# A change to a kernel

A Trainium2 kernel in raw Bass. Each change is traced through the code before it is run; then its result is given, and at the end why.

## The inputs

From the reference program:

~~~python
kernel_name = 'mk_gps_d1_gnn_r8_2c2545'
~~~

The reference program's inputs, by name, type and shape:

~~~text
x: float32 [6250, 256]
src: int32 [106250]
dst: int32 [106250]
L0_gnn_W0_0: float32 [256, 512]
L0_gnn_b0_0: float32 [512]
L0_gnn_W1_0: float32 [256, 512]
L0_gnn_b1_0: float32 [512]
L0_gnn_W0_1: float32 [512, 256]
L0_gnn_b0_1: float32 [256]
L0_gnn_W1_1: float32 [512, 256]
L0_gnn_b1_1: float32 [256]
L0_mix_Wq: float32 [256, 256]
L0_mix_bq: float32 [256]
L0_mix_Wk: float32 [256, 256]
L0_mix_bk: float32 [256]
L0_mix_Wv: float32 [256, 256]
L0_mix_bv: float32 [256]
L0_mix_Wfc: float32 [256, 256]
L0_mix_bfc: float32 [256]
L0_ffn_Wg: float32 [256, 8]
L0_ffn_bg: float32 [8]
L0_ffn_bias: float32 [8]
L0_ffn_W1: float32 [8, 256, 512]
L0_ffn_b1: float32 [8, 512]
L0_ffn_W2: float32 [8, 512, 256]
L0_ffn_b2: float32 [8, 256]
~~~

## The kernel

This version passes the check below. Parts that the changes do not touch are left out, as marked.

~~~python
import concourse.bass as bass
from concourse import mybir
from contextlib import ExitStack
F32, F16, I32 = mybir.dt.float32, mybir.dt.float16, mybir.dt.int32
U32, BF16 = mybir.dt.uint32, mybir.dt.bfloat16
ALU, ACT, AX = mybir.AluOpType, mybir.ActivationFunctionType, mybir.AxisListType
RADD = bass.bass_isa.ReduceOp.add
P = 128
N, D, F, EXPERTS, HEADS = 6250, 256, 512, 8, 8
EDGES = 106250
T = -(-N // P)
LAST = N - (T - 1) * P
E = 832
EP = E + 8
G = 8
GROUPS = E // G
# ... lines 17 to 21 left out
SLOTS = TRASH + P * EP
TC = T + 3
QB = 4
Q = TC // QB
LEAD = 3
S = 2048.0
W = 7
# ... lines 29 to 31 left out
def gps_layer(nc, io):
    ctx = ExitStack()
    with ctx:
        ctx.enter_context(nc.allow_non_contiguous_dma(reason="bias columns"))
        def sb(name, shape, dt=F32):
            return ctx.enter_context(nc.sbuf_tensor(name, shape, dt))
        def sem(name):
            return ctx.enter_context(nc.semaphore(name))
        slots_dram = nc.dram_tensor("slots_dram", [SLOTS, 1], I32).ap()
        feat_dram = nc.dram_tensor("feat_dram", [(T + 1) * P, 2 * D], F16).ap()
        sum_dram = nc.dram_tensor("sum_dram", [(T + 2) * P, 2 * D], F32).ap()
# ... lines 43 to 49 stand in the diff
        R3i = R3[:, :].bitcast(I32)
        R3h = R3[:, :].bitcast(F16)
        def words(i):
            return slice(i * EP, (i + 1) * EP)
# ... lines 54 to 60 stand in the diff
        inval = R3[:, words(10)]
        half0 = 11 * EP * 2
        fTi, fTj, fHi, fLo = (R3h[:, half0 + i * EP:half0 + (i + 1) * EP] for i in range(4))
# ... lines 64 to 71 left out
        ident = sb("ident", [P, P])
        zeros16 = sb("zeros16", [P, P], F16)
        neg4 = sb("neg4", [P, 4, P], F16)
        ones = sb("ones", [P, P])
        epsc = sb("epsc", [P, 1])
# ... lines 77 to 81 left out
        zb = sb("zb", [P, D])
        Ms = sb("Ms", [P, 2, D])
        deg = sb("deg", [P, T])
# ... lines 85 to 91 stand in the diff
        iscA = sb("iscA", [P, EXPERTS])
        csA = sb("csA", [P, EXPERTS])
        b1A = sb("b1A", [P, EXPERTS * 4])
# ... lines 95 to 102 stand in the diff
        big = sb("big", [P, BIG])
        bigh = big[:, :].bitcast(F16)
        bigi = big[:, :].bitcast(I32)
        def BB(q):
            return q % 4 if q < 12 else 4
        def blocks(q):
            return QB if q < Q - 1 else 2
        def Y4(i):
            return 4 + (i % 3 if i < 6 else 3)
        banks = [ctx.enter_context(nc.psum_tensor(f"bank{i}", [P, 512], F32)) for i in range(8)]
# ... lines 113 to 116 left out
            def f32(self, *shape):
                n = 1
                for s in shape:
                    n *= s
                ap = big[:, self.at:self.at + n]
                self.at += n
                assert self.at <= BIG, self.at
                return ap
# ... lines 125 to 140 left out
        sp1 = Space()
        OHi = [sp1.f16(T * G).rearrange("p (m g) -> p m g", g=G) for _ in range(2)]
        OHj = [sp1.f16(T * G).rearrange("p (m g) -> p m g", g=G) for _ in range(2)]
        at_L = sp1.at
        LHi = [sp1.f16(P * G).rearrange("p (m g) -> p m g", g=G) for _ in range(2)]
        LLo = [sp1.f16(P * G).rearrange("p (m g) -> p m g", g=G) for _ in range(2)]
        at_T = sp1.at
        OHiT = [sp1.f16(G * P) for _ in range(2)]
        sqs = big[:, at_T:at_T + 1024]
        Mm = [sp1.f16(G * P).rearrange("p (g e) -> p g e", g=G) for _ in range(2)]
        Tsn = [sp1.f16((G + 1) * T).rearrange("p (g j) -> p g j", j=T) for _ in range(2)]
        prod = sp1.f32(G * T).rearrange("p (g j) -> p g j", j=T)
        d1 = sp1.f32(G)
        rr = sp1.f32(G)
        ee = sp1.f32(G)
        bb = sp1.f32(G)
        pp = sp1.f32(G)
        ov = sp1.f32(G)
        tq = sp1.f32(G)
# ... lines 160 to 172 stand in the diff
        sp2 = Space(at_T + 1024)
        WfT, Rs = (sp2.f32(2 * D).rearrange("p (k n) -> p k n", k=2) for _ in range(2))
        bqc = sp1.f32(2)
        rows = sp1.f32(9 * D).rearrange("p (r n) -> p r n", r=9)
        BK, BV, BFC, B01, B11, SV, SK, ZB, SPARE = range(9)
        degT = sp1.f32(P)
# ... lines 179 to 184 left out
        OT = [sp3b.f16(P * QB).rearrange("p (m b) -> p m b", b=QB) for _ in range(Q)]
        OU = [sp3b.f16(P * QB).rearrange("p (m b) -> p m b", b=QB) for _ in range(Q)]
        Ab = [sp3b.f16(QB * P) for _ in range(Q)]
# ... lines 188 to 208 left out
        xT4 = [sp4.f32(W * D) for _ in range(2)]
# ... lines 210 to 229 left out
        lg, mx, comb, combs, c0 = (tiles8() for _ in range(5))
# ... lines 231 to 234 left out
        wslot = [R2[:, 8 * F * e:8 * F * (e + 1)] for e in range(6)]
# ... lines 236 to 238 left out
        def R3t(t, part):
            return R3h[:, t * 2 * D + part * D:t * 2 * D + (part + 1) * D] if isinstance(t, int) else \
                R3h[:, bass.ds(t * (2 * D) + part * D, D)]
        def w1(e, part, k):
            return wslot[e][:, part * 2 * F + k * F:part * 2 * F + (k + 1) * F]
# ... lines 244 to 255 stand in the diff
        s_tp = sem("s_tp")
        s_ot = sem("s_ot")
        s_eq = sem("s_eq")
        s_h = sem("s_h")
        s_m = sem("s_m")
        s_t = sem("s_t")
        s_r = sem("s_r")
        s_rk = sem("s_rk")
        s_pos = sem("s_pos")
        s_stage = sem("s_stage")
        s_sc = [sem("s_sc0"), sem("s_sc1")]
        s_stat = sem("s_stat")
        s_std = sem("s_std")
        s_xn = sem("s_xn")
        s_xhi = sem("s_xhi")
        s_xl = sem("s_xl")
        s_xlo = sem("s_xlo")
        s_xt = sem("s_xt")
        s_xtc = sem("s_xtc")
# ... lines 275 to 296 left out
        s_bl = [sem(f"s_bl{i}") for i in range(2)]
        s_ab = [sem(f"s_ab{i}") for i in range(2)]
        s_ap = [sem(f"s_ap{i}") for i in range(2)]
        s_ag = [sem(f"s_ag{i}") for i in range(2)]
        s_an = [sem(f"s_an{i}") for i in range(2)]
        s_at = sem("s_at")
        s_ac = sem("s_ac")
        s_xr = sem("s_xr")
# ... lines 305 to 311 stand in the diff
        s_sc2 = sem("s_sc2")
        s_hp = sem("s_hp")
        s_hr = sem("s_hr")
# ... lines 315 to 358 left out
        def _(sp):
            sp.wait_ge(s_blank, 1)
            for end, arr in (("src", eS), ("dst", eD)):
                v = io[end][0:(P - 1) * E].rearrange("(p c) -> p c", c=E)
                sp.dma_start(arr[0:112, 0:E], v[0:112, :]).then_inc(s_edges, 16)
                sp.dma_start(arr[112:127, 0:E], v[112:127, :]).then_inc(s_edges, 16)
                sp.dma_start(arr[127:128, 0:LASTE],
                             io[end][(P - 1) * E:EDGES].rearrange("(a n) -> a n", a=1)).then_inc(s_edges, 16)
# ... lines 367 to 372 stand in the diff
                sp.dma_start(dst, io[name].rearrange("(k p) n -> p k n", p=P)).then_inc(s_w, 16)
            for name, r in (("L0_mix_bk", BK), ("L0_mix_bv", BV), ("L0_mix_bfc", BFC),
                            ("L0_gnn_b0_1", B01), ("L0_gnn_b1_1", B11)):
                sp.dma_start(rows[0:1, r, :], io[name].rearrange("(a n) -> a n", a=1)).then_inc(s_w, 16)
# ... lines 377 to 408 stand in the diff
            with sp.Fori(1, T // W // 2) as k:
                for par in range(2):
                    sp.wait_ge(s_yp, k * (2 * W) + par * W)
# ... lines 412 to 418 left out
            sp.dma_start(graw, io["L0_ffn_Wg"].rearrange("(k p) n -> p k n", p=P)).then_inc(s_gl, 16)
            sp.dma_start(xres, io["x"][0:P, :]).then_inc(s_xr, 16)
            with sp.Fori(1, T - 1) as t:
                sp.wait_ge(s_xrf, t + 1)
                sp.dma_start(xres, io["x"][bass.ds(t * P, P), :]).then_inc(s_xr, 16)
                sp.dma_start(x2_dram[bass.ds(t * P - P, P), :], x2b).then_inc(s_x2, 16)
            sp.wait_ge(s_xrf, T)
            sp.dma_start(xres[0:LAST, :], io["x"][(T - 1) * P:N, :]).then_inc(s_xr, 16)
# ... lines 427 to 429 left out
            sp.wait_ge(s_ap[1], Q + T * Q)
# ... lines 431 to 435 left out
            for r, name in enumerate(("L0_ffn_bg", "L0_ffn_bias")):
                sp.dma_start(grows[0:1, r, :], io[name].rearrange("(a n) -> a n", a=1)).then_inc(s_wg, 16)
            sp.dma_start(b2s[0:EXPERTS, :], io["L0_ffn_b2"]).then_inc(s_st, 16)
# ... lines 439 to 449 left out
            sp.dma_start(io["out"][(T - 1) * P:N, :], acc[0:LAST, W - 1, :]).then_inc(s_o5, 16)
# ... lines 451 to 453 left out
        def _(pool):
# ... lines 455 to 463 left out
            nc.gpsimd.memset(ident[:, :], 0.0)
            nc.gpsimd.memset(ident16[:, :], 0.0)
            nc.gpsimd.memset(ones[:, :], 1.0)
            nc.gpsimd.memset(epsc[:, :], EPS)
# ... lines 468 to 470 left out
            for m in (ident, ident16):
# ... lines 472 to 476 left out
            nc.gpsimd.affine_select(out=hv, in_=hv, compare_op=ALU.is_ge, fill=0.0, base=0,
                                    pattern=[[P, 2], [-(D // HEADS), HEADS], [0, D // HEADS]], channel_multiplier=1)
            pool.drain()
# ... lines 480 to 504 stand in the diff
            pool.wait_ge(s_ends, 32)
            nc.gpsimd.memset(R3[:, :], 0.0).then_inc(s_r3, 1)
            def wait(s, n):
                pool.drain()
                pool.wait_ge(s, n)
                nc.gpsimd.tensor_tensor(pwait[:, 0:1], ones[:, 0:1], ones[:, 0:1], ALU.add)
            def overflow(L):
                pool.dma_start(feat_dram[0:T * P, :].rearrange("(t p) c -> p t c", p=P),
                               R2[:, :].rearrange("p (t c) -> p t c", t=T)).then_inc(s_of[L], 16)
                pool.dma_start(feat_dram[T * P:(T + 1) * P, :], zeros32[:, :].bitcast(F16)).then_inc(s_of[L], 16)
                for i in range(2):
                    pool.dma_start(sum_dram[:, i * D:(i + 1) * D].rearrange("(t p) c -> p t c", p=P),
                                   zeros32[:, :].rearrange("p (a c) -> p a c", a=1).to_broadcast([P, T + 2, D]))\
                        .then_inc(s_of[L], 16)
                wait(s_of[L], 64)
                with pool.Fori(0, E) as c:
                    for i in range(2):
# ... lines 522 to 526 left out
                        pool.indirect_dma_start(out=oX, out_offset=None, in_=feat_dram,
                                                in_offset=bass.IndirectOffsetOnAxis(ap=oa, axis=0)).then_inc(s_ox[L], 16)
                        pool.indirect_dma_start(out=oA, out_offset=None, in_=sum_dram,
                                                in_offset=bass.IndirectOffsetOnAxis(ap=ob, axis=0)).then_inc(s_oy[L], 16)
                        wait(s_o5v[L], m + 1)
                        pool.indirect_dma_start(out=sum_dram, out_offset=bass.IndirectOffsetOnAxis(ap=ow, axis=0),
                                                in_=oN, in_offset=None).then_inc(s_os[L], 16)
# ... lines 534 to 538 left out
            pool.wait_ge(s_xlo, 1 + T)
# ... lines 540 to 569 left out
        def _(dve):
# ... lines 571 to 575 left out
            v.memset(small[:, 0:1], 0.0).then_inc(s_t, 1)
            v.memset(small[:, 1:2], 0.0).then_inc(s_rk, 1)
            v.memset(small[:, 2:3], 0.0).then_inc(s_xtc, 1)
            v.memset(small[:, 3:4], 0.0).then_inc(s_ac, 1)
            v.memset(small[:, 4:5], 0.0).then_inc(s_an[0], 1)
            v.memset(small[:, 5:6], 0.0).then_inc(s_an[1], 1)
            v.memset(small[:, 6:7], 0.0).then_inc(s_zc, 3)
            v.memset(small[:, 7:8], 0.0).then_inc(s_xrf, 1)
            v.memset(small[:, 8:9], 0.0).then_inc(s_da, 4)
            v.memset(small[:, 9:10], 0.0).then_inc(s_us, 4)
            v.memset(small[:, 11:12], 0.0).then_inc(s_lr, 1)
# ... lines 587 to 606 left out
            v.tensor_scalar(rec, rec, 257.0, None, ALU.add)
            dve.drain()
            dve.wait_ge(s_const, 1)
            def onehots(par, g):
                dve.wait_ge(s_r, g + 1)
                for out, key, pat, m in ((OHi, fTi, iota49, T), (OHj, fTj, iota49, T),
                                         (LHi, fHi, iota128, P), (LLo, fLo, iota128, P)):
                    kb = key[:, bass.ds(g * G, G)].rearrange("p (a b) -> p a b", a=1).to_broadcast([P, m, G])
                    last = v.tensor_tensor(out[par], pat[:, :, :], kb, ALU.is_equal)
                last.then_inc(s_oh, 1)
            def counts(par, g):
                dve.wait_ge(s_h, g + 1)
                v.tensor_copy(Tsn[par][0:T, 0, :], Tsn[1 - par][0:T, G, :])
                t0 = Tsn[1 - par][0:T, G, :].rearrange("p (a j) -> p a j", a=1).to_broadcast([T, G, T])
# ... lines 621 to 627 stand in the diff
                                OHj[par].rearrange("p j g -> p g j"), ALU.mult).then_inc(s_rk, 1)
                dve.drain()
                v.tensor_reduce(rank[:, sl], prod, AX.X, ALU.add)
                dve.drain()
                v.scalar_tensor_tensor(out=d1, in0=rank[:, sl], scalar=float(P), in1=diag[:, sl],
                                       op0=ALU.is_ge, op1=ALU.mult)
                dve.drain()
                v.scalar_tensor_tensor(out=rr, in0=d1, scalar=-float(P), in1=rank[:, sl],
                                       op0=ALU.mult, op1=ALU.add)
                v.tensor_tensor(ee, d1, delta[:, sl], ALU.mult)
                dve.drain()
                v.tensor_tensor(bb, ee, binb[:, sl], ALU.add)
                v.scalar_tensor_tensor(out=ov, in0=rr, scalar=float(P), in1=inval[:, sl],
                                       op0=ALU.is_ge, op1=ALU.max)
                dve.drain()
                v.tensor_copy(delta[:, sl], ov)
                v.scalar_tensor_tensor(out=pp, in0=rr, scalar=float(COLS), in1=bb, op0=ALU.mult, op1=ALU.add)
                dve.drain()
                v.scalar_tensor_tensor(out=tq, in0=pp, scalar=-1.0, in1=trash[:, sl], op0=ALU.mult, op1=ALU.add)
# ... lines 647 to 692 stand in the diff
                return ap.rearrange("p (k n) -> p k n", k=2)
            dve.wait_ge(s_pm, 1)
            v.tensor_copy(Gs[:, 0, :], banks[6][:, 0:D + 1])
            copied(v.tensor_copy(Gs[:, 1, :], banks[7][:, 0:D + 1]))
            for i, dst in enumerate((WkT, WvT, WfT)):
                dve.wait_ge(s_pm, 2 + i)
                copied(v.tensor_copy(dst, k2(banks[i][:, :])))
            dve.wait_ge(s_pm, 5)
            v.tensor_copy(B1s, k2(banks[3][:, :]))
            v.tensor_copy(rows[0:1, SV, :], banks[4][0:1, 0:D])
            copied(v.scalar_tensor_tensor(out=rows[0:1, SK, :], in0=rows[0:1, BK, :], scalar=float(N),
                                          in1=banks[4][0:1, D:2 * D], op0=ALU.mult, op1=ALU.add))
            dve.wait_ge(s_pm, 6)
            copied(v.scalar_tensor_tensor(out=PTs, in0=k2(banks[0][:, :]), scalar=1.0 / N, in1=hmask,
                                          op0=ALU.mult, op1=ALU.mult))
            dve.wait_ge(s_pm, 7)
            copied(v.tensor_copy(Rs, k2(banks[1][:, :])))
            dve.wait_ge(s_pm, 8)
            v.tensor_copy(Ms[:, :, :], k2(banks[2][:, :]))
            v.tensor_tensor(rows[0:1, ZB, :], banks[3][0:1, 0:D], rows[0:1, BFC, :], ALU.add)
            v.tensor_tensor(bhs[:, :], bh[:, 0, :], bh[:, 1, :], ALU.add)
            dve.drain()
            v.tensor_tensor(rows[0:1, SPARE, :], rows[0:1, ZB, :], rows[0:1, B01, :], ALU.add)
            dve.drain()
# ... lines 717 to 723 stand in the diff
            copied(v.reciprocal(rdeg[:, :], deg[:, :]))
            dve.drain()
            copied(v.tensor_scalar(rd1[:, :], rdeg[:, :], 1.0 / S, None, ALU.mult))
            dve.wait_ge(s_sr, 1)
            v.tensor_tensor(small[:, 44:45], small[:, 40:41], small[:, 41:42], ALU.add)
            dve.drain()
            v.scalar_tensor_tensor(out=small[:, 45:46], in0=small[:, 44:45], scalar=float(D) ** 0.5,
                                   in1=small[:, 42:43], op0=ALU.mult, op1=ALU.add)
            dve.drain()
            v.tensor_tensor(small[:, 46:47], small[:, 45:46], small[:, 43:44], ALU.mult)
            dve.drain()
            v.tensor_scalar(small[:, 47:48], small[:, 46:47], 2.0 ** -100, 2.0 ** 120, ALU.max, ALU.min)
# ... lines 736 to 744 left out
            v.tensor_scalar(rd2[:, :], rdeg[:, :], small[:, 52:53], None, ALU.mult).then_inc(s_sc2, 1)
# ... lines 746 to 756 left out
            v.memset(small[:, 57:58], 0.0).then_inc(s_flag, 1)
# ... lines 758 to 784 left out
            v.memset(small[:, 10:11], 0.0).then_inc(s_tabs, 1)
            def pairs(L, n, q, col):
                dve.wait_ge(s_bl[L], n + 1)
# ... lines 788 to 799 left out
            def place1(t):
                dve.wait_ge(s_at, t + 1)
                v.tensor_copy(R3[:, bass.ds(t * D, D)], banks[6][:, 0:D]).then_inc(s_ac, 1)
            def finish2(t):
# ... lines 804 to 816 left out
                v.bn_aggr(x2m, x2s).then_inc(s_v2, 1)
            def normal2(t):
# ... lines 819 to 821 left out
                v.tensor_scalar(x2n, x2b, x2m[:, 0:1], x2r, ALU.subtract, ALU.mult).then_inc(s_n2, 1)
            def low2(t):
                dve.wait_ge(s_h2, t + 1)
                v.scalar_tensor_tensor(out=R3t(t, 1), in0=banks[6][:, 0:D], scalar=S, in1=R3t(t, 0),
                                       op0=ALU.mult, op1=ALU.subtract).then_inc(s_l2, 1)
# ... lines 827 to 830 left out
            def overflow(L, rd):
                with dve.Fori(0, E) as c:
                    for i in range(2):
# ... lines 834 to 837 left out
                        v.tensor_copy(oB, obf.to_broadcast([P, P])).then_inc(s_o1[L], 1)
# ... lines 839 to 853 left out
                with dve.Fori(0, T) as t:
# ... lines 855 to 861 left out
                    v.tensor_copy(R3[:, bass.ds(t * D, D)], oN[:, D:2 * D]).then_inc(s_o6[L], 1)
# ... lines 863 to 879 left out
            def tile4(n, i):
# ... lines 881 to 884 left out
                v.tensor_tensor(ylo[0], bank[:, 0:D], R2[:, bass.ds(n * 2 * D, D)],
                                ALU.subtract).then_inc(s_zc, 1)
# ... lines 887 to 972 left out
            v.tensor_tensor(gw[:, :, 0:1], mx[:, :, 1:2], mx[:, :, 0:1], ALU.subtract).then_inc(s_lv, 1)
# ... lines 974 to 993 left out
            def lowh(g, e):
                for h, (t0, tn) in enumerate(HALF):
                    for f in range(4):
                        j = 4 * h + f
                        dve.wait_ge(s_ua, g * 64 + 8 * e + j + 5)
                        v.tensor_tensor(hlo[e % 2][:, f, t0 * P:(t0 + tn) * P], h32[j % 4][:, 0:tn * P],
                                        hhi[e % 2][:, f, t0 * P:(t0 + tn) * P], ALU.subtract).then_inc(s_us, 1)
# ... lines 1001 to 1032 left out
        def _(act):
            a = nc.scalar
            act.wait_ge(s_const, 1)
            for n, c in ((1, s_ot), (1, s_m), (1, s_xlo), (4, s_ab[0]), (4, s_ab[1]), (2, s_ag[0]), (2, s_ag[1]),
                         (4, s_hr), (1, s_yl), (4, s_ua), (1, s_cc)):
                a.activation(cred[:, 0:1], ones[:, 0:1], ACT.Copy).then_inc(c, n)
                act.drain()
            def group1(par, g):
                act.wait_ge(s_tp, g + 1)
                act.wait_ge(s_r, g + 1)
                a.activation(OHiT[par][0:T, :], bank0h[0:T, :], ACT.Copy).then_inc(s_ot, 1)
                act.wait_ge(s_eq, g + 1)
                for h in range(2):
# ... lines 1046 to 1065 stand in the diff
                dst = sqs[:, 0:4] if j == 2 else sqs.rearrange("p (k n) -> p k n", k=2 if j < 2 else 4)
                last = a.activation(dst, src, ACT.Square, accum_out=small[:, 32 + j:33 + j])
                act.drain()
            a.activation(cred[:, 1:2], ones[:, 0:1], ACT.Copy).then_inc(s_sq, 1)
            act.wait_ge(s_sp, 1)
            a.activation(small[:, 40:44], banks[3][:, 0:4], ACT.Sqrt).then_inc(s_sr, 1)
            def evac(L, n, q):
                act.wait_ge(s_bl[L], n + 1 + Q)
                act.wait_ge(s_ap[L], n + 1)
                n = blocks(q) * P
                a.activation(Ab[q][:, 0:n], banks[BB(q)][:, 0:n], ACT.Copy).then_inc(s_ab[L], 1)
            def copy(L, t, bank):
                act.wait_ge(s_ap[L], (t + 1) * Q + Q)
                act.wait_ge(s_an[L], t + 1)
                a.activation(aggr, bank[:, :], ACT.Copy).then_inc(s_ag[L], 1)
            def deviation(t):
                act.wait_ge(s_v2, t + 1)
                a.activation(x2r, x2m[:, 1:2], ACT.Sqrt, bias=epsc[:, :]).then_inc(s_d2, 1)
            def high2(t):
                act.wait_ge(s_t2, t + 1)
                a.activation(R3t(t, 0), banks[6][:, 0:D], ACT.Copy, scale=S).then_inc(s_h2, 1)
# ... lines 1087 to 1105 left out
            def squares(e):
# ... lines 1107 to 1113 left out
                a.activation(cred[:, 1:2], ones[:, 0:1], ACT.Copy).then_inc(s_wq, 1)
                act.drain()
            def norms(e):
                act.wait_ge(s_wr, e + 1)
                a.activation(nr3, nr3, ACT.Sqrt).then_inc(s_wt, 1)
# ... lines 1119 to 1129 left out
            with act.Fori(0, T // W) as g:
                for h, (t0, tn) in enumerate(HALF):
                    for f in range(4):
# ... lines 1133 to 1136 left out
                        a.activation(hT[:, f, t0 * P:(t0 + tn) * P], banks[f][:, 0:tn * P], ACT.Relu,
                                     bias=bhs[:, f:f + 1]).then_inc(s_hr, 1)
                for i in range(W):
                    n = g * W + i
                    act.wait_ge(s_yp, n + 1 + W)
                    a.activation(R2[:, bass.ds(n * 2 * D, D)],
                                 banks[Y4(i)][:, 0:D], ACT.Copy).then_inc(s_yh, 1)
                    act.wait_ge(s_zc, n + 4)
                    a.activation(R2[:, bass.ds(n * 2 * D + D, D)], ylo[0], ACT.Copy, scale=S).then_inc(s_yl, 1)
# ... lines 1146 to 1155 left out
            with act.Fori(0, T // W) as g:
                for e in range(EXPERTS):
                    for h, (t0, tn) in enumerate(HALF):
                        for f in range(4):
# ... lines 1160 to 1165 left out
                            a.activation(hhi[e % 2][:, f, t0 * P:(t0 + tn) * P], banks[j % 4][:, 0:tn * P],
                                         ACT.Relu, bias=bi, scale=sc)
                            a.activation(h32[j % 4][:, 0:tn * P], banks[j % 4][:, 0:tn * P],
                                         ACT.Relu, bias=bi, scale=sc).then_inc(s_ua, 1)
                    if e == 3:
                        for j in range(2):
                            act.wait_ge(s_ct, 2 * g + j + 1)
                            n = 4 if j == 0 else 3
                            last = a.activation(combT[0:8, 4 * j:4 * j + n, :],
                                                banks[6 + j][0:8, 0:n * P].rearrange("p (t n) -> p t n", n=P), ACT.Copy)
                        last.then_inc(s_cc, 1)
        @block.tensor
# ... lines 1178 to 1187 stand in the diff
                pe.wait_ge(s_t, g + 1)
                for c in range(G):
                    mm(banks[3][0:T, c * T:G * T], OHi[par][:, :, c],
                       OHj[par][:, :, c].rearrange("p (a j) -> p a j", a=1).to_broadcast([P, G - c, T]),
                       start=(c == 0), stop=(c == G - 1))
                for c in range(G):
# ... lines 1194 to 1201 stand in the diff
                    mm(banks[1 + h][:, :], ident16[:, :], neg4[:, :, :].rearrange("p c e -> p (c e)"),
                       start=True, stop=False)
                pe.wait_ge(s_ot, g + 2)
                for c in range(G):
                    ot = OHiT[par][0:T, c * P:(c + 1) * P]
                    last = mm(banks[1 + c // 4][:, (c % 4) * P:(c % 4 + 1) * P], ot, ot, start=False, stop=(c % 4 == 3))
                last.then_inc(s_eq, 1)
            def groupF(par, g):
                pe.wait_ge(s_m, g + 2)
                pe.wait_ge(s_t, g + 2)
                pe.wait_ge(s_rk, g + 1)
                for c in range(G):
                    o = banks[4][:, c * T:(c + 1) * T]
# ... lines 1215 to 1243 stand in the diff
                if i == 0:
                    pe.wait_ge(s_xtc, T + 1)
                for kt in range(2):
                    for dt in range(2):
                        last = nc.tensor.transpose(banks[i][:, dt * D + kt * P:dt * D + (kt + 1) * P],
                                                   wgt[:, kt, dt * P:(dt + 1) * P], ident[:, :])
                last.then_inc(s_pm, 1)
            pe.wait_ge(s_vm, 3)
            for gt in range(2):
                for dt in range(2):
                    mm(banks[3][:, gt * D:(gt + 1) * D], Gs[:, dt, gt * P:(gt + 1) * P], WvT[:, dt, :],
                       start=(dt == 0), stop=(dt == 1))
            for r, wt in ((0, WvT), (1, WkT)):
                for dt in range(2):
                    last = mm(banks[4][0:1, r * D:(r + 1) * D], Gs[:, dt, D:D + 1], wt[:, dt, :],
# ... lines 1259 to 1283 left out
            mm(banks[4][:, 0:D], ones[0:1, :], rows[0:1, ZB, :], start=True, stop=True).then_inc(s_pm, 1)
            pe.wait_ge(s_vm, 10)
            nc.tensor.transpose(banks[1][:, 0:T], degT[0:T, :], ident[0:T, 0:T]).then_inc(s_pm, 1)
            pe.wait_ge(s_sq, 1)
            mm(banks[3][:, 0:4], ones[:, :], small[:, 32:36], start=True, stop=True).then_inc(s_sp, 1)
# ... lines 1289 to 1291 left out
            mm(banks[2][:, 0:1], ones[:, :], small[:, 56:57], start=True, stop=True).then_inc(s_fp, 1)
            pe.wait_ge(s_flag, 2)
            lacking = pe.value_load(flag[0:1, 0:1])
            def overflow(L):
                with pe.Fori(0, E) as c:
                    for i in range(2):
                        m = 2 * c + i
                        pe.wait_ge(s_o1[L], m + 1)
                        nc.tensor.transpose(banks[0][:, 0:P], oB, ident[:, :]).then_inc(s_o2[L], 1)
                        pe.wait_ge(s_ox[L], m * 16 + 16)
                        pe.wait_ge(s_o3[L], m + 1)
                        mm(banks[1][:, :], oSel, oX, start=True, stop=True).then_inc(s_o4[L], 1)
            def build(L, n, q):
# ... lines 1305 to 1311 left out
                last.then_inc(s_bl[L], 1)
            def apply(L, t, q, bank):
                if q == 0:
                    pe.wait_ge(s_ag[L], t + 1)
                pe.wait_ge(s_ab[L], t * Q + q + 5)
# ... lines 1317 to 1320 left out
                last.then_inc(s_ap[L], 1)
# ... lines 1322 to 1356 left out
            pe.wait_ge(s_xhi, T)
            pe.wait_ge(s_xlo, 1 + T)
# ... lines 1359 to 1366 left out
            pe.wait_ge(s_ab[0], T * Q + LEAD + 4)
            pe.wait_ge(s_ag[0], 2 + T)
            def hidden(g, par, need):
                pe.wait_ge(s_x4[par], need)
                for h, (t0, tn) in enumerate(HALF):
                    xv = xT4[par][:, t0 * D:(t0 + tn) * D].rearrange("p (t k n) -> p t k n", t=tn, k=2)
# ... lines 1373 to 1407 left out
            pe.wait_ge(s_ab[1], T * Q + LEAD + 4)
# ... lines 1409 to 1411 left out
            mm(banks[7][:, 0:8], ones[0:1, :], grows[0:1, 2, :], start=True, stop=True).then_inc(s_gp, 1)
            pe.wait_ge(s_st, 16)
            with pe.Fori(0, T // W) as g:
                def up(e):
                    pe.wait_ge(s_we[e], 16)
                    for h, (t0, tn) in enumerate(HALF):
                        xv = R3h[:, bass.ds(g * (W * 2 * D) + t0 * 2 * D, tn * 2 * D)]\
# ... lines 1419 to 1476 left out
def kernel(**inputs):
# ... lines 1478 to 1482 left out
    arrays, io = {}, {}
    for name in _INS:
        a = _np.ascontiguousarray(inputs[name])
        arrays[f"in_{name}_dram"] = a
        io[name] = nc.dram_tensor(f"in_{name}_dram", a.shape, _mybir.dt.from_np(a.dtype), kind="ExternalInput").ap()
    io["out"] = nc.dram_tensor("out_dram", (N, D), _mybir.dt.float32, kind="ExternalOutput").ap()
# ... lines 1489 to 1491 left out
~~~

## The check

Each version is built for the chip and then run in the instruction-level simulator with its race detector on. The run must end, and the outputs must be finite and agree with the reference within bounds. A version can fail by a data race, a semaphore race, a deadlock, NaN or inf, wrong values, a read of memory that it has not written, or a refusal by the build. The simulator fills memory that was never written with NaN and refuses most reads of bytes that still belong to an earlier tile.

## Change 1, to the kernel above

~~~diff
--- before.py
+++ after.py
@@ -43,7 +43,7 @@
         ends_dram = nc.dram_tensor("ends_dram", [2, P, EP], I32).ap()
         w_dram = nc.dram_tensor("w_dram", [EXPERTS, P, 8 * F], F16).ap()
         x2_dram = nc.dram_tensor("x2_dram", [T * P, D], F32).ap()
-        xT_dram = nc.dram_tensor("xT_dram", [T // W, P, W * D], F32).ap()
+        xT_dram = nc.dram_tensor("xT_dram", [T * P, D], F32).ap()
         R2 = sb("R2", [P, T * 2 * D], F16)
         R3 = sb("R3", [P, T * D])
         R2f = R2[:, :].bitcast(F32)
@@ -54,7 +54,7 @@
         eS, eD = R3i[:, words(0)], R3i[:, words(1)]
         eHi, eLo = R3i[:, words(2)], R3i[:, words(3)]
         eTi, eTj = R3i[:, words(4)], R3i[:, words(5)]
-        rank, posI = R3[:, words(4)], R3i[:, words(5)]
+        rank = R3[:, words(4)]
         rec = R3i[:, words(6)]
         binb, diag = R3[:, words(7)], R3[:, words(8)]
         delta = R3[:, words(9)]
@@ -85,7 +85,7 @@
         rdeg = sb("rdeg", [P, T])
         rd1 = sb("rd1", [P, T])
         rd2 = sb("rd2", [P, T])
-        stats = sb("stats", [P, W, 6])
+        stats = sb("stats", [P, 6])
         iota8 = sb("iota8", [P, 8])
         zeros32 = sb("zeros32", [P, D])
         cred = sb("cred", [P, 2])
@@ -95,8 +95,8 @@
         zrow = sb("zrow", [P, 1])
         flag = sb("flag", [P, 1], I32)
         pwait = sb("pwait", [P, 1])
-        mv = sb("mv", [P, W, 2])
-        rstd = sb("rstd", [P, W])
+        mv = sb("mv", [P, 2])
+        rstd = sb("rstd", [P, 1])
         small = sb("small", [P, 64])
         smalli = small[:, :].bitcast(I32)
         BIG = 17330
@@ -160,13 +160,13 @@
         tr = sp1.f32(G)
         stP = [sb(f"stP{i}", [P, G], I32) for i in range(2)]
         stR = [sb(f"stR{i}", [P, G], I32) for i in range(2)]
-        xs = [sp1.f32(D + 1) for _ in range(W)]
-        xlo = [sp1.f32(D) for _ in range(2)]
+        xs = sp1.f32(D + 1)
+        xlo = sp1.f32(D)
         Gs = sp1.f32(2 * (D + 1)).rearrange("p (k n) -> p k n", k=2)
         Wq, Wk, Wv, Wfc = (sp1.f32(2 * D).rearrange("p (k n) -> p k n", k=2) for _ in range(4))
         hmask = sp1.f32(2 * D).rearrange("p (k n) -> p k n", k=2)
-        xin = sp1.f32(W * D)
-        xst = sp1.f32(W * D)
+        xin = sp1.f32(D)
+        xst = sp1.f32(D)
         sp2 = Space(at_L)
         WkT, WvT, B1s, PTs = (sp2.f32(2 * D).rearrange("p (k n) -> p k n", k=2) for _ in range(4))
         assert sp2.at <= at_T
@@ -244,12 +244,14 @@
         def w2(e, part, k):
             return wslot[e][:, (2 + part) * 2 * F + k * D:(2 + part) * 2 * F + (k + 1) * D]
         slotZ = R2[:, 0:2 * COLS].bitcast(I32)
+        DEG = 3 * P
         s_const = sem("s_const")
         s_blank = sem("s_blank")
         s_edges = sem("s_edges")
         s_zero = sem("s_zero")
         s_table = sem("s_table")
         s_x = sem("s_x")
+        s_xz = sem("s_xz")
         s_w = sem("s_w")
         s_keys = sem("s_keys")
         s_oh = sem("s_oh")
@@ -305,7 +307,6 @@
         s_xrf = sem("s_xrf")
         s_x4 = [sem(f"s_x4{i}") for i in range(2)]
         s_xT = sem("s_xT")
-        s_xp = sem("s_xp")
         s_sq = sem("s_sq")
         s_sp = sem("s_sp")
         s_sr = sem("s_sr")
@@ -367,6 +368,8 @@
             sp.wait_ge(s_zero, 1)
             sp.dma_start(slots_dram[0:TRASH, :].rearrange("(p c) a -> p (c a)", p=P),
                          slotZ[:, :]).then_inc(s_table, 16)
+            sp.dma_start(xin, io["x"][0:P, :]).then_inc(s_x, 16)
+            sp.dma_start(rows[0:1, SPARE, 0:64], io["L0_mix_bk"][0:64].rearrange("(a n) -> a n", a=1)).then_inc(s_xT, 16)
             for name, dst in (("L0_mix_Wq", Wq), ("L0_mix_Wk", Wk), ("L0_mix_Wv", Wv), ("L0_mix_Wfc", Wfc),
                               ("L0_gnn_W0_0", W0s), ("L0_gnn_W1_0", W1s),
                               ("L0_gnn_W1_1", Wc[:, :, 0:D]), ("L0_gnn_W0_1", Wc[:, :, D:2 * D])):
@@ -377,32 +380,30 @@
             sp.dma_start(bqc, io["L0_mix_bq"].rearrange("(k p) -> p k", p=P)).then_inc(s_w, 16)
             sp.dma_start(bh[:, 0, :], io["L0_gnn_b0_0"].rearrange("(k p) -> p k", p=P)).then_inc(s_w, 16)
             sp.dma_start(bh[:, 1, :], io["L0_gnn_b1_0"].rearrange("(k p) -> p k", p=P)).then_inc(s_w, 16)
-            xv = io["x"][0:(T - 1) * P, :].rearrange("(t p) c -> p t c", p=P)
-            xiv = xin.rearrange("p (t c) -> p t c", c=D)
-            sp.dma_start(rows[0:1, 8, 0:D], io["L0_mix_bk"].rearrange("(a n) -> a n", a=1)).then_inc(s_xT, 16)
-            sp.dma_start(xiv, xv[:, 0:W, :]).then_inc(s_x, 16)
-            with sp.Fori(1, T // W - 1) as b:
-                sp.wait_ge(s_xn, b * W)
-                sp.dma_start(xiv, io["x"][bass.ds(b * (W * P), W * P), :].rearrange("(t p) c -> p t c", p=P))\
-                  .then_inc(s_x, 16)
-                sp.wait_ge(s_xp, b)
-                sp.dma_start(xT_dram[bass.ds(b - 1, 1), :, :].rearrange("a p c -> (a p) c"), xst).then_inc(s_xT, 16)
-            sp.wait_ge(s_xn, T - W)
-            sp.dma_start(xiv[:, 0:W - 1, :], xv[:, T - W:T - 1, :]).then_inc(s_x, 16)
-            sp.dma_start(xiv[0:LAST, W - 1, :], io["x"][(T - 1) * P:N, :]).then_inc(s_x, 16)
-            sp.dma_start(xiv[LAST:P, W - 1, :], zeros32[LAST:P, :]).then_inc(s_x, 16)
-            for b in (T // W - 2, T // W - 1):
-                sp.wait_ge(s_xp, b + 1)
-                sp.dma_start(xT_dram[b, :, :], xst).then_inc(s_xT, 16)
-            sp.wait_ge(s_sc[0], 16 * G * (GROUPS // 2))
-            sp.wait_ge(s_sc[1], 16 * G * (GROUPS // 2))
+            with sp.Fori(1, T - 1) as t:
+                sp.wait_ge(s_xn, t)
+                sp.dma_start(xin, io["x"][bass.ds(t * P, P), :]).then_inc(s_x, 16)
+                sp.wait_ge(s_xtc, t + 1)
+                sp.dma_start(xT_dram[bass.ds(t * P - P, P), :], xst).then_inc(s_xT, 16)
+            sp.wait_ge(s_xn, T - 1)
+            sp.dma_start(xin[LAST:P, :], zeros32[LAST:P, :]).then_inc(s_xz, 16)
+            sp.wait_ge(s_xz, 16)
+            sp.dma_start(xin[0:LAST, :], io["x"][(T - 1) * P:N, :]).then_inc(s_x, 16)
+            for t in (T - 2, T - 1):
+                sp.wait_ge(s_xtc, t + 2)
+                sp.dma_start(xT_dram[t * P:(t + 1) * P, :], xst).then_inc(s_xT, 16)
+            sp.wait_ge(s_sc[0], 16 + 16 * G * (GROUPS // 2))
+            sp.wait_ge(s_sc[1], 16 + 16 * G * (GROUPS // 2))
             sp.wait_ge(s_vm, 12)
             sp.wait_ge(s_pm, 10)
             sp.wait_ge(s_sr, 1)
-            sp.wait_ge(s_xT, 16 + 16 * (T // W))
+            sp.wait_ge(s_xT, 16 + 16 * T)
             sp.dma_start(slotI, slots_dram[0:TRASH, :].rearrange("(p c) a -> p (c a)", p=P)).then_inc(s_slot, 16)
             def load4(g, par):
-                sp.dma_start(xT4[par], xT_dram[bass.ds(g, 1), :, :].rearrange("a p c -> (a p) c")).then_inc(s_x4[par], 16)
+                rows4 = xT_dram[g * (W * P):(g + 1) * (W * P), :] if isinstance(g, int) else \
+                    xT_dram[bass.ds(g * (W * P), W * P), :]
+                sp.dma_start(xT4[par].rearrange("p (t c) -> p t c", t=W),
+                             rows4.rearrange("(t p) c -> p t c", p=P)).then_inc(s_x4[par], 16)
             sp.wait_ge(s_ac, 1 + T)
             load4(0, 0)
             load4(1, 1)
@@ -480,25 +481,20 @@
             nc.gpsimd.affine_select(out=hv, in_=hv, compare_op=ALU.is_ge, fill=0.0, base=D // HEADS - 1,
                                     pattern=[[-P, 2], [D // HEADS, HEADS], [0, D // HEADS]],
                                     channel_multiplier=-1).then_inc(s_const, 1)
+            for i in range(2):
+                pool.dma_start(rows[0:1, SPARE, 64 * (i + 1):64 * (i + 2)],
+                               io["L0_mix_bk"][0:64].rearrange("(a n) -> a n", a=1)).then_inc(s_sc[i], 16)
+            nc.gpsimd.memset(pwait[:, :], 0.0).then_inc(s_stage, 1)
             pool.wait_ge(s_table, 16)
-            def scatter(k, par, first):
-                g = 2 * k + par
-                pool.wait_ge(s_pos, g + 1)
-                if not first:
-                    pool.wait_ge(s_sc[par], 16 * G * k)
-                nc.gpsimd.tensor_copy(stP[par][:, :], posI[:, bass.ds(g * G, G)])
-                nc.gpsimd.tensor_copy(stR[par][:, :], rec[:, bass.ds(g * G, G)]).then_inc(s_stage, 1)
-                pool.wait_ge(s_stage, g + 1)
-                nc.gpsimd.tensor_tensor(pwait[:, 0:1], ones[:, 0:1], ones[:, 0:1], ALU.add)
-                for c in range(G):
-                    pool.indirect_dma_start(
-                        out=slots_dram, out_offset=bass.IndirectOffsetOnAxis(ap=stP[par][:, c:c + 1], axis=0),
-                        in_=stR[par][:, c:c + 1], in_offset=None).then_inc(s_sc[par], 16)
-            scatter(0, 0, True)
-            scatter(0, 1, True)
-            with pool.Fori(1, GROUPS // 2) as k:
-                scatter(k, 0, False)
-                scatter(k, 1, False)
+            with pool.Fori(0, GROUPS // 2) as k:
+                for par in range(2):
+                    pool.wait_ge(s_pos, 2 * k + par + 1)
+                    pool.wait_ge(s_stage, 2 * k + par + 1)
+                    nc.gpsimd.tensor_tensor(pwait[:, 0:1], ones[:, 0:1], ones[:, 0:1], ALU.add).then_inc(s_stage, 1)
+                    for c in range(G):
+                        pool.indirect_dma_start(
+                            out=slots_dram, out_offset=bass.IndirectOffsetOnAxis(ap=stP[par][:, c:c + 1], axis=0),
+                            in_=stR[par][:, c:c + 1], in_offset=None).then_inc(s_sc[par], 16)
             pool.wait_ge(s_flag, 2)
             for i, ends in enumerate((eS, eD)):
                 pool.dma_start(ends_dram[i, :, :], ends).then_inc(s_ends, 16)
@@ -621,7 +617,7 @@
                 v.scalar_tensor_tensor(out=Tsn[par][0:T, 1:G + 1, :], in0=t0, scalar=1024.0,
                                        in1=banks[3][0:T, 0:G * T].rearrange("p (g j) -> p g j", j=T),
                                        op0=ALU.min, op1=ALU.add).then_inc(s_t, 1)
-            def ranks(par, g):
+            def ranks(par, g, k):
                 sl = bass.ds(g * G, G)
                 dve.wait_ge(s_r, g + 3)
                 v.tensor_tensor(prod, banks[4][:, 0:G * T].rearrange("p (g j) -> p g j", j=T),
@@ -647,46 +643,51 @@
                 dve.drain()
                 v.tensor_tensor(tr, tq, ov, ALU.mult)
                 dve.drain()
-                v.tensor_tensor(posI[:, sl], tr, pp, ALU.add).then_inc(s_pos, 1)
+                dve.wait_ge(s_sc[par], 16 * G * k + 16)
+                v.tensor_copy(stR[par][:, :], rec[:, sl])
+                v.tensor_tensor(stP[par][:, :], tr, pp, ALU.add).then_inc(s_pos, 1)
+            def variance(t):
+                dve.wait_ge(s_x, 16 * t + 16)
+                v.bn_stats(stats[:, :], xin)
+                dve.drain()
+                v.bn_aggr(mv[:, :], stats[:, :]).then_inc(s_stat, 1)
+            def normal(t):
+                dve.wait_ge(s_std, t + 1)
+                v.reciprocal(rstd[:, :], rstd[:, :])
+                dve.drain()
+                dve.wait_ge(s_xt, t + 1)
+                v.tensor_scalar(xs[:, 0:D], xin, mv[:, 0:1], rstd[:, 0:1],
+                                ALU.subtract, ALU.mult).then_inc(s_xn, 1)
+            def low(t):
+                dve.wait_ge(s_xhi, t + 1)
+                dve.wait_ge(s_xlo, t + 1)
+                v.scalar_tensor_tensor(out=xlo, in0=xs[:, 0:D], scalar=S, in1=R2[:, bass.ds(t * 2 * D, D)],
+                                       op0=ALU.mult, op1=ALU.subtract).then_inc(s_xl, 1)
+            def place(t):
+                dve.wait_ge(s_xt, t + 2)
+                dve.wait_ge(s_xT, 16 * t + 16)
+                v.tensor_copy(xst, banks[5][:, 0:D]).then_inc(s_xtc, 1)
+            def two_groups(k, norm):
+                onehots(1, 2 * k + 1)
+                if norm:
+                    variance(k)
+                counts(0, 2 * k)
+                ranks(0, 2 * k, k)
+                if norm:
+                    normal(k)
+                onehots(0, 2 * k + 2)
+                if norm:
+                    low(k)
+                counts(1, 2 * k + 1)
+                ranks(1, 2 * k + 1, k)
+                if norm:
+                    place(k)
+            v.memset(xs[:, D:D + 1], 1.0)
             onehots(0, 0)
-            with dve.Fori(0, GROUPS // 2) as k:
-                for par in range(2):
-                    g = 2 * k + par
-                    onehots(1 - par, g + 1)
-                    counts(par, g)
-                    ranks(par, g)
-            for i in range(W):
-                v.memset(xs[i][:, D:D + 1], 1.0)
-            def stats_of(b, need):
-                dve.wait_ge(s_x, need)
-                for i in range(W):
-                    v.bn_stats(stats[:, i, :], xin[:, i * D:(i + 1) * D])
-                dve.drain()
-                for i in range(W):
-                    v.bn_aggr(mv[:, i, :], stats[:, i, :])
-                dve.drain()
-                v.tensor_copy(rstd[:, 0:W], mv[:, 0:W, 1]).then_inc(s_stat, 1)
-                dve.wait_ge(s_std, b + 1)
-                v.reciprocal(rstd[:, 0:W], rstd[:, 0:W])
-                dve.drain()
-                dve.wait_ge(s_xT, 16 * b + 16)
-                for i in range(W):
-                    t = b * W + i
-                    dve.wait_ge(s_xt, t + 1)
-                    dve.wait_ge(s_xlo, t + 1)
-                    v.tensor_scalar(xs[i][:, 0:D], xin[:, i * D:(i + 1) * D], mv[:, i, 0:1],
-                                    rstd[:, i:i + 1], ALU.subtract, ALU.mult).then_inc(s_xn, 1)
-                    dve.wait_ge(s_xhi, t + 1)
-                    v.scalar_tensor_tensor(out=xlo[0], in0=xs[i][:, 0:D], scalar=S,
-                                           in1=R2[:, bass.ds(t * 2 * D, D)],
-                                           op0=ALU.mult, op1=ALU.subtract).then_inc(s_xl, 1)
-                    dve.wait_ge(s_xt, t + 1 + W)
-                    v.tensor_copy(xst[:, i * D:(i + 1) * D], banks[0][:, 0:D]).then_inc(s_xtc, 1)
-                dve.drain()
-                v.memset(small[:, 10:11], 0.0).then_inc(s_xp, 1)
-            with dve.Fori(0, T // W - 1) as b:
-                stats_of(b, 16 * b + 16)
-            stats_of(T // W - 1, 16 * (T // W + 2))
+            with dve.Fori(0, T) as k:
+                two_groups(k, True)
+            with dve.Fori(T, GROUPS // 2) as k:
+                two_groups(k, False)
             def copied(ins):
                 ins.then_inc(s_vm, 1)
             def k2(ap):
@@ -717,7 +718,7 @@
             copied(v.tensor_tensor(rows[0:1, ZB, :], rows[0:1, SPARE, :], rows[0:1, B11, :], ALU.add))
             dve.wait_ge(s_pm, 9)
             copied(v.tensor_copy(zb[:, :], banks[4][:, 0:D]))
-            copied(v.tensor_copy(degT[0:T, :], banks[5][0:T, 0:P]))
+            copied(v.tensor_copy(degT[0:T, :], banks[6][0:T, DEG:DEG + P]))
             dve.wait_ge(s_pm, 10)
             v.tensor_scalar(deg[:, :], banks[1][:, 0:T], 1.0, None, ALU.max)
             dve.drain()
@@ -1046,20 +1047,24 @@
                     last = a.activation(Mm[par][:, 4 * h:4 * h + 4, :],
                                         banks[1 + h][:, :].rearrange("p (g e) -> p g e", e=P), ACT.Relu)
                 last.then_inc(s_m, 1)
-            with act.Fori(0, GROUPS // 2) as k:
+            def deviation1(t):
+                act.wait_ge(s_stat, t + 1)
+                a.activation(rstd[:, :], mv[:, 1:2], ACT.Sqrt, bias=epsc[:, :]).then_inc(s_std, 1)
+            def parts1(t):
+                act.wait_ge(s_xn, t + 1)
+                a.activation(R2[:, bass.ds(t * 2 * D, D)], xs[:, 0:D], ACT.Copy, scale=S).then_inc(s_xhi, 1)
+                act.wait_ge(s_xl, t + 1)
+                a.activation(R2[:, bass.ds(t * 2 * D + D, D)], xlo, ACT.Copy, scale=S).then_inc(s_xlo, 1)
+            act.wait_ge(s_table, 16)
+            with act.Fori(0, T) as k:
+                group1(0, 2 * k)
+                deviation1(k)
+                group1(1, 2 * k + 1)
+                parts1(k)
+            with act.Fori(T, GROUPS // 2) as k:
                 group1(0, 2 * k)
                 group1(1, 2 * k + 1)
             group1(0, GROUPS)
-            act.wait_ge(s_table, 16)
-            with act.Fori(0, T // W) as b:
-                act.wait_ge(s_stat, b + 1)
-                a.activation(rstd[:, 0:W], rstd[:, 0:W], ACT.Sqrt, bias=epsc[:, :]).then_inc(s_std, 1)
-                for i in range(W):
-                    t = b * W + i
-                    act.wait_ge(s_xn, t + 1)
-                    a.activation(R2[:, bass.ds(t * 2 * D, D)], xs[i][:, 0:D], ACT.Copy, scale=S).then_inc(s_xhi, 1)
-                    act.wait_ge(s_xl, t + 1)
-                    a.activation(R2[:, bass.ds(t * 2 * D + D, D)], xlo[0], ACT.Copy, scale=S).then_inc(s_xlo, 1)
             act.wait_ge(s_w, 16 * 16)
             act.wait_ge(s_vm, 8)
             for j, src in enumerate((W0s, W1s, bhs[:, :], Wc[:, :, 0:D])):
@@ -1178,10 +1183,11 @@
         def _(pe):
             mm = nc.tensor.matmul
             pe.wait_ge(s_const, 1)
-            for n, c in ((2, s_r), (W, s_xt), (Q, s_bl[0]), (Q, s_bl[1]), (Q, s_ap[0]), (Q, s_ap[1]),
+            for n, c in ((2, s_r), (1, s_xt), (Q, s_bl[0]), (Q, s_bl[1]), (Q, s_ap[0]), (Q, s_ap[1]),
                          (W, s_yp), (8, s_dp)):
                 mm(banks[6][:, 0:P], zeros16[:, :], zeros16[:, :], start=True, stop=True).then_inc(c, n)
-            mm(banks[5][0:T, 0:P], zeros16[:, 0:T], zeros16[:, :], start=True, stop=False)
+            for h in range(2):
+                mm(banks[6 + h][:, :], zeros16[:, :], zeros16[:, 0:1].to_broadcast([P, 512]), start=True, stop=False)
             def groupA(par, g):
                 pe.wait_ge(s_ot, g + 1)
                 pe.wait_ge(s_oh, g + 1)
@@ -1194,8 +1200,8 @@
                     last = nc.tensor.transpose(bank0h[0:T, c * P:(c + 1) * P], OHi[par][:, :, c], ident16[:, :])
                 last.then_inc(s_tp, 1)
                 for c in range(G):
-                    mm(banks[5][0:T, 0:P], OHi[par][:, :, c], LHi[par][:, :, c], start=False, stop=False)
-                    last = mm(banks[5][0:T, 0:P], OHj[par][:, :, c], LLo[par][:, :, c], start=False, stop=False)
+                    mm(banks[6][0:T, DEG:DEG + P], OHi[par][:, :, c], LHi[par][:, :, c], start=False, stop=False)
+                    last = mm(banks[6][0:T, DEG:DEG + P], OHj[par][:, :, c], LLo[par][:, :, c], start=False, stop=False)
                 last.then_inc(s_h, 1)
                 pe.wait_ge(s_m, g + 1)
                 for h in range(2):
@@ -1215,29 +1221,31 @@
                     mm(o, Mm[par][:, c, :], OHj[par][:, :, c], start=True, stop=False)
                     last = mm(o, OHiT[par][0:T, c * P:(c + 1) * P], Tsn[par][0:T, c, :], start=False, stop=True)
                 last.then_inc(s_r, 1)
+            def gram(t):
+                pe.wait_ge(s_xn, t + 1)
+                pe.wait_ge(s_xtc, t + 1)
+                for h in range(2):
+                    nc.tensor.transpose(banks[5][:, h * P:(h + 1) * P], xs[:, h * P:(h + 1) * P], ident[:, :])
+                for h in range(2):
+                    last = mm(banks[6 + h][:, 0:D + 1], xs[:, h * P:(h + 1) * P], xs[:, 0:D + 1],
+                              start=False, stop=False)
+                last.then_inc(s_xt, 1)
+            def two_groups(k, norm):
+                groupF(0, 2 * k)
+                groupA(1, 2 * k + 1)
+                if norm:
+                    gram(k)
+                groupF(1, 2 * k + 1)
+                groupA(0, 2 * k + 2)
             groupA(0, 0)
-            with pe.Fori(0, GROUPS // 2) as k:
-                for par in range(2):
-                    g = 2 * k + par
-                    groupF(par, g)
-                    groupA(1 - par, g + 1)
+            with pe.Fori(0, T) as k:
+                two_groups(k, True)
+            with pe.Fori(T, GROUPS // 2) as k:
+                two_groups(k, False)
             pe.wait_ge(s_ot, GROUPS + 2)
+            pe.wait_ge(s_m, GROUPS + 2)
             pe.wait_ge(s_rk, GROUPS + 1)
-            for h in range(2):
-                mm(banks[6 + h][:, :], zeros16[:, :], zeros16[:, 0:1].to_broadcast([P, 512]), start=True, stop=False)
-            with pe.Fori(0, T // W) as b:
-                for i in range(W):
-                    t = b * W + i
-                    pe.wait_ge(s_xn, t + 1)
-                    pe.wait_ge(s_xtc, t + 1)
-                    for h in range(2):
-                        nc.tensor.transpose(banks[0][:, h * P:(h + 1) * P], xs[i][:, h * P:(h + 1) * P], ident[:, :])
-                    for h in range(2):
-                        last = mm(banks[6 + h][:, 0:D + 1], xs[i][:, h * P:(h + 1) * P], xs[i][:, 0:D + 1],
-                                  start=False, stop=False)
-                    last.then_inc(s_xt, 1)
             pe.wait_ge(s_w, 16 * 16)
-            mm(banks[5][0:T, 0:P], zeros16[:, 0:T], zeros16[:, :], start=False, stop=True)
             mm(banks[6][:, 0:P], zeros16[:, :], zeros16[:, :], start=False, stop=True)
             mm(banks[7][:, 0:P], zeros16[:, :], zeros16[:, :], start=False, stop=True).then_inc(s_pm, 1)
             for i, wgt in enumerate((Wk, Wv, Wfc)):
~~~

### Trace

1. Hunks in order.
- `xT_dram` becomes `[T*P, D]`; the name `posI` is dropped; `stats`, `mv`, `rstd` lose W.
- `xs`, `xlo`, `xin`, `xst` become single tiles in `sp1`; `DEG = 3*P`; `s_xz` is added and `s_xp` removed.
- SP: first x load and the `s_xT` dummy move earlier; per-tile load/store loop; `s_sc` totals gain 16; `load4` uses row slices.
- Pool: two dummy DMAs on `s_sc`, an `s_stage` seed, and scatter without staging copies.
- DVE: `ranks` writes `stR`/`stP`; `variance`, `normal`, `low`, `place` run inside the group loop; `degT` reads bank 6.
- ACT: `deviation1`, `parts1` join the group loop; `s_table` wait moves up.
- PE: `s_xt` seed 1; banks 6 and 7 opened early; degrees in bank 6 columns 384..511; `gram` uses bank 5; `s_m` wait added.

2. Constants: N = 6250 gives T = 49, LAST = 106, GROUPS = 104. DVE, ACT and PE each loop over 0..48 with a tile and over 49..51 without, so groups 0..103 are covered once. `onehots(0, 2k+2)` ends at g = 104, columns 832..839 of EP = 840. In range.

3. SP input counts. The early load gives `s_x` = 16; loop trips t = 1..47 bring it to 768; the last load gives 784. `variance(t)` waits `16 * t + 16`: 16, 400 at t = 24, 784 at t = 48. Overwrite of `xin` for t waits `s_xn` ≥ t, incremented by `normal(t-1)`, the last reader of `xin`. For t = 48 the zero fill of partitions 106..127 is awaited through `s_xz` ≥ 16 before the final load is issued, so `s_x` = 784 covers both. Closed.

4. Store counts. The dummy sets `s_xT` = 16. `place(0)` waits 16; `place(1)` waits 32, which is store 0; `place(48)` waits 784, the dummy plus stores 0..47. SP stores tile t-1 at `s_xtc` ≥ t+1; with the seed 1, `place(t-1)` reaches that. The tail waits 49 and 50, met by `place(47)` and `place(48)`. Final `16 + 16 * T` = 800 is exact. Only one transfer on each of these semaphores is pending when its threshold matters, so the Trainium skill's DMA warning about two flights filling one count does not bite.

5. DRAM layout: `load4` reads `(t p) c -> p t c` into `[p, t, c]`, with W tiles of D columns. Tile t occupies rows 128t..128t+127. That is the former per-partition order, so `hidden` sees the same bytes. First group is rows 0..895, last 5376..6271.

6. Scatter staging. Can DVE overwrite `stP[par]` while a DMA reads it? `dve.wait_ge(s_sc[par], 16 * G * k + 16)`: 16 for k = 0 (dummy), 144 for k = 1 (dummy plus eight scatters), 6544 for k = 51. The scatters of k are issued only after `s_pos`, hence after this wait. SP's final 16+128*52 = 6672 matches. `stR` is written before the incrementing `stP` write on the same FIFO engine; Pool waits `s_pos` ≥ 2k+par+1. `s_stage` is seeded 1 by the `pwait` memset and rises by one per trip, so each wait sees its own predecessor. The new `stP` write is an fp32-path operation: slot numbers are far below 2^24, and `rec` was already put through a DVE fp32 add of 257. The dtype conversion of `stP` is the one that `posI` had.

7. Dummy destinations: row SPARE, columns 0..63, 64..127 and 128..191, disjoint. DVE later writes SPARE after having waited on `s_xT` and both `s_sc`. No race.

8. DVE and ACT tile chain. `variance` drains between `bn_stats` and `bn_aggr`; `deviation1(t)` waits `s_stat`; `normal` waits `s_std`, drains after the reciprocal. Is `rstd` overwritten early by ACT? `s_stat` t+1 is after `normal(t-1)` and a drain on DVE. Is `mv` overwritten early? `normal(t-1)` had awaited ACT's read. `xs` has three foreign uses: `gram(t-1)` by `s_xt` ≥ t+1 (seed 1), ACT's high copy by `s_xhi` in `low(t-1)`, and the DVE read in `low(t-1)`, which ran earlier; its completion is known through `s_xl`→`s_xlo` only in `low(t)`, but drains in `ranks` lie between. `xlo` is guarded by `s_xlo` ≥ t+1, seeded 1. The ones column is written by `v.memset(xs[:, D:D + 1], 1.0)` before the loop and `normal` touches only 0..255.

9. R2 is written during grouping now. Its printed other user is `slotZ`, read by the `s_table` DMA; `act.wait_ge(s_table, 16)` precedes the loop. Lines 64 to 71 and 77 to 81, where `iota49`, `iota128` and `trash` are placed, are left out; nothing printed puts them in R2.

10. Deadlock, trip k.
- PE `groupF(2k)` needs `counts(0,2k)` and `group1(2k)`; both rest on `groupA(2k)` of the previous trip.
- `groupA(2k+1)` needs `onehots(1,2k+1)`, first in DVE's trip, and ACT `group1(1,2k+1)` after `deviation1(k)`; the latter needs `variance(k)`, before `counts`.
- `gram(k)` needs `normal(k)`, which follows `ranks(0,2k)` and needs only `groupF(2k)`, and `place(k-1)`.
- `groupF(2k+1)` needs `counts(1,2k+1)`, after `low(k)`, which needs `parts1(k)`, after `group1(1,2k+1)`. PE has already issued that group's `s_eq`.
- `groupA(0,2k+2)` needs `onehots(0,2k+2)`, before `low(k)`, then ACT's next `group1`, after `parts1(k)`.

For k = 0, the seeds `s_r` = 2, `s_t` = 1, `s_m` = 1, `s_ot` = 1, `s_rk` = 1 start it. At k = 48 SP needs `place(47)` before storing it, but loads x first. No cycle appears.

11. PSUM. Does a start in bank 6 clear gram or degree bits? The seed matmuls on bank 6 come first; then each whole bank is opened with zero and every later write in 6 and 7 has `start=False`, in columns 0..256 and 384..511. The Trainium skill's PSUM page says a start clears the whole bank in the written quadrants; here no second start follows. The degree tile of 49 partitions accumulates on zeros set by the 128-partition opening. In the grouping phase bank 5 now holds only the transposes: `gram(t)` waits `s_xtc` ≥ t+1, DVE reads after `s_xt` ≥ t+2. Bank 0 stays with the groups. Banks 6 and 7 are not read by DVE before `s_pm` 1.

12. Does bank 6 survive until `degT` at `s_pm` 9? DVE's reads for 2..9 name banks 0 to 4; lines 1259 to 1283 of PE are left out, and no printed PE line between `s_pm` 1 and `s_pm` 9 writes bank 6.

13. Overlays after the loop: `sqs`, `WfT`, `Rs` lie over `OHiT` and `Mm`, at_T and at_T+1024. ACT's last `group1(0, 104)` brings `s_ot` and `s_m` to 106; PE waits both before `s_pm`, and DVE overwrites after `s_pm`. The added `s_m` wait is what carries this now. `sp1` only shrinks.

14. Operands: fp32 transposes to PSUM, Pool touching SBUF only, 257-column matmuls within a bank, `bn_stats` over 256 columns as before. Legal.

15. Weighing: no fault was found. The riskiest new access is the degree accumulation sharing bank 6 with the gram, closed by the single full-bank `start=True` before both; next is `xs` as a single buffer, closed by `s_xt` ≥ t+1 with `s_xhi`. Residual doubt is the unseen R2 placement. The forecast is a pass.

Verdict before the run: it passes the check (chance of passing: 83 in 100).

### Result

The version passed the check.

## Why change 1 passed

A near version failed with a data race:

~~~text
RaceCondition: Single-core race (core 0)
WRITE(big) without proper synchronization with prior op WRITE(big) that updates s_xT to 16, but this WRITE only waited on s_xT >= 0. Both are SDMA packets (numbered per (queue, engine) ring, over the whole run, in the order their producers registered them): prior is packets on HWDGE queue of SP (qSPDynamicHW) engines 0 (#8 on engine 0); current is packets on HWDGE queue of SP (qSPDynamicHW) engines 0 (#9 on engine 0): same ring (engine 0), but no packet from #8 up to (not including) #9 carries DMB or WB, and a bit on the later packet itself orders nothing before it. Remedy: DMB or WB on the ea [cut]
[cut]
~~~

From that version to this one:

~~~diff
--- before.py
+++ after.py
@@ -265,4 +265,5 @@
         s_rk = sem("s_rk")
         s_pos = sem("s_pos")
+        s_stage = sem("s_stage")
         s_sc = [sem("s_sc0"), sem("s_sc1")]
         s_stat = sem("s_stat")
@@ -369,6 +370,5 @@
                          slotZ[:, :]).then_inc(s_table, 16)
             sp.dma_start(xin, io["x"][0:P, :]).then_inc(s_x, 16)
-            for c in (s_xT, s_sc[0], s_sc[1]):
-                sp.dma_start(rows[0:1, SPARE, 0:D], io["L0_mix_bk"].rearrange("(a n) -> a n", a=1)).then_inc(c, 16)
+            sp.dma_start(rows[0:1, SPARE, 0:64], io["L0_mix_bk"][0:64].rearrange("(a n) -> a n", a=1)).then_inc(s_xT, 16)
             for name, dst in (("L0_mix_Wq", Wq), ("L0_mix_Wk", Wk), ("L0_mix_Wv", Wv), ("L0_mix_Wfc", Wfc),
                               ("L0_gnn_W0_0", W0s), ("L0_gnn_W1_0", W1s),
@@ -482,9 +482,14 @@
                                     pattern=[[-P, 2], [D // HEADS, HEADS], [0, D // HEADS]],
                                     channel_multiplier=-1).then_inc(s_const, 1)
+            for i in range(2):
+                pool.dma_start(rows[0:1, SPARE, 64 * (i + 1):64 * (i + 2)],
+                               io["L0_mix_bk"][0:64].rearrange("(a n) -> a n", a=1)).then_inc(s_sc[i], 16)
+            nc.gpsimd.memset(pwait[:, :], 0.0).then_inc(s_stage, 1)
             pool.wait_ge(s_table, 16)
             with pool.Fori(0, GROUPS // 2) as k:
                 for par in range(2):
                     pool.wait_ge(s_pos, 2 * k + par + 1)
-                    nc.gpsimd.tensor_tensor(pwait[:, 0:1], ones[:, 0:1], ones[:, 0:1], ALU.add)
+                    pool.wait_ge(s_stage, 2 * k + par + 1)
+                    nc.gpsimd.tensor_tensor(pwait[:, 0:1], ones[:, 0:1], ones[:, 0:1], ALU.add).then_inc(s_stage, 1)
                     for c in range(G):
                         pool.indirect_dma_start(
@@ -1239,4 +1244,5 @@
                 two_groups(k, False)
             pe.wait_ge(s_ot, GROUPS + 2)
+            pe.wait_ge(s_m, GROUPS + 2)
             pe.wait_ge(s_rk, GROUPS + 1)
             pe.wait_ge(s_w, 16 * 16)
~~~

The easiest place to break was the set of transfers added only to raise `s_xT`, `s_sc[0]` and `s_sc[1]` to 16 before their first real use. All write row `SPARE` of `rows`, which lies in `big`. Here SP writes columns 0..63, and Pool writes `64 * (i + 1):64 * (i + 2)`, that is 64..127 and 128..191, so no byte is written twice by them.

The near version issued all three from SP into `rows[0:1, SPARE, 0:D]`. Its message names a WRITE(big) that raises `s_xT` to 16 and a later WRITE(big) that waited only on `s_xT >= 0`, packets #8 and #9 of one ring. The later one is likely the `s_sc[0]` copy, issued next; the message does not name it. The deciding rule is in the message and in the Trainium skill's DMA page: two DMAs through one queue are not ordered; without the barrier bits (DMB or WB) that the message names, which the skill says are set inside the descriptor generators, the order a kernel author has is a wait on the first one's completion semaphore.

DVE's later write of `SPARE` is safe because `place` waits for `s_xT` and `ranks` for both `s_sc` beforehand.

The other shared place, `banks[6]`, holds because each whole bank is opened once and the gram and degree matmuls use `start=False` in columns 0..256 and 384..511.

On a chip. No chip run of this version is shown, and a pass in the simulator leaves that open.

The trace in hindsight. The forecast was right. Step 7 decided it: it set down the waits before DVE's write of `SPARE` and the three disjoint ranges, which the near version lacked. Step 15 ranked bank 6 as the riskiest instead.

Step 6 is false in "rises by one per trip": `s_stage` rises by two per `Fori` trip, one per group; the wait `2 * k + par + 1` still matches.

Step 8 counts three foreign uses of `xs`, but the read in `low` is DVE's own. Step 9 calls `slotZ` the printed other user of `R2`; `wslot` and the `feat_dram` copy in `overflow` are printed too, though they come later.

Step 10 is false in "needs only `groupF(2k)`": `normal(k)` also waits for `deviation1(k)` and `gram(k-1)`, and `ranks` before it waits through `s_sc` for the previous trip's scatters. Those scatters need earlier `ranks`, `s_table` from before the loop and `s_stage` from Pool's own earlier instruction, so no cycle arises.

Step 11's "every later write in 6 and 7 has `start=False`" holds only for the grouping phase: the much later `mm(banks[7][:, 0:8], ...)` has `start=True`.

Step 9 rested on left-out lines for the placement of `iota49`, `iota128` and `trash`, step 12 on left-out PE lines, and step 6's slot bound on left-out `TRASH`. The pass settles these for the simulator only.

To carry over. When a change adds dummy DMAs only to seed semaphores, check that their destination bytes are disjoint or that a completion wait separates them, even when they share one queue and write the same data.
